# A change to a kernel

A Trainium2 kernel in raw Bass. Each change is traced through the code before it is run; then its result is given, and at the end why.

## The inputs

The reference program's inputs, by name, type and shape:

~~~text
L0_attn_x: float32 [1, 2048, 128]
L0_attn_Wq: float32 [16, 128, 64]
L0_attn_Wk: float32 [16, 128, 64]
L0_attn_Wv: float32 [16, 128, 64]
L0_attn_Wp: float32 [1024, 128]
L0_attn_bp: float32 [128]
L0_attn_rel_table: float32 [33, 16]
L0_ffn_w_gate: float32 [352, 128]
L0_ffn_w_up: float32 [352, 128]
L0_ffn_w_down: float32 [128, 352]
~~~

## The kernel

This version passes the check below. Parts that the changes do not touch are left out, as marked.

~~~python
from contextlib import ExitStack
import concourse.bass as bass
from concourse import mybir
F32 = mybir.dt.float32
F16 = mybir.dt.float16
BF16 = mybir.dt.bfloat16
I32 = mybir.dt.int32
ALU = mybir.AluOpType
ACT = mybir.ActivationFunctionType
AX = mybir.AxisListType
RMAX = bass.bass_isa.ReduceOp.max
P = 128
T = 2048
C = 128
H = 16
D = 64
I = 352
BLOCK = 16
MAX_REL = 16
NT = T // P
NC4 = T // 512
NCH = T // 256
BAND = P + MAX_REL
VW = 2 * D + 2
BIG = 2.0 ** 100
EPS = 1e-5
GROUPS = []
for _c in range(NCH):
    _tiles = [(j, 256) for j in range(2 * _c + 1)] + [(2 * _c + 1, 128)]
    for _a in range(0, len(_tiles), 4):
        GROUPS.append((_c, [(j, 256 * n, w) for n, (j, w) in enumerate(_tiles[_a:_a + 4])]))
NG = len(GROUPS)
LAST_GROUP = [max(g for g in range(NG) if GROUPS[g][0] == c) for c in range(NCH)]
def group_columns(g):
    _, tiles = GROUPS[g]
    return tiles[-1][1] + tiles[-1][2]
def band_regions(g):
    c, tiles = GROUPS[g]
    out = []
    for j, col, _ in tiles:
        if j == 2 * c:
            out.append((col, BAND, 0))
        if j == 2 * c + 1:
            out.append((col, P, 0))
        if j == 2 * c - 1:
            out.append((col, MAX_REL, P))
    return out
BANDED = [g for g in range(NG) if band_regions(g)]
N_BAND = sum(len(band_regions(g)) for g in range(NG))
def bands_through(g):
    return sum(len(band_regions(x)) for x in range(g + 1))
def max_items(tiles):
    items = [([(i, 512 * n, 512, 0)], [4 * i + n]) for i in tiles for n in range((i + 1) // 4)]
    items += [([(i, 512 * ((i + 1) // 4), 384, 0)], [4 * i + (i + 1) // 4]) for i in tiles if i % 4 == 2]
    for keys in (256, 128):
        pair = [i for i in tiles if (i + 1) % 4 == keys // P]
        items.append(([(i, 512 * ((i + 1) // 4), keys, keys * n) for n, i in enumerate(pair)],
                      [4 * i + (i + 1) // 4 for i in pair]))
    return items
NM0 = len(max_items(range(NT // 2)))
MAX_ITEMS = max_items(range(NT // 2)) + max_items(range(NT // 2, NT))
NM = len(MAX_ITEMS)
assert NM % 2 == 0
HI_LAG, LO_LAG, LAG = 2, 3, 4
NR = 5
MAX_AT = 2
PEEL = 6
POOL_LO = {g for g in range(NG) if g in (1, 3, 5, 7, 9, 11, 13, 15, 16, 17, 19)}
DVE_HI = {g for g in range(NG) if g in (2, 4, 8, 12, 14, 16, 18)}
def through(g, kind):
    return sum(1 for x in range(g + 1) if x in kind)
ACT_HI = {g for g in range(NG) if g not in DVE_HI}
DVE_LO = {g for g in range(NG) if g not in POOL_LO}
BANK_USES = {1: ("proj", 1, 3), 3: ("mb", 0, 2), 5: ("mb", 0, 3), 9: ("mb", 1, 0), 11: ("mb", 1, 1),
             14: ("proj", 2, 0), 17: ("proj", 2, 1), 19: ("proj", 2, 2)}
ODD_USES = {7: ("tr", 0, 0), 12: ("tr", 0, 1), 16: ("tr", 0, 2)}
EVEN_USES = {4: ("tr", -1, 3)}
ITEMS_AT = []
_n = 0
for _s in range(MAX_AT, MAX_AT + NG):
    _k = 1 if BANK_USES.get(_s % NG, ("",))[0] == "proj" else 2
    ITEMS_AT.append(list(range(_n, _n + _k)))
    _n += _k
assert _n == NM
PRE_ITEMS = ITEMS_AT[NG - MAX_AT][0]
def slot_items(u, heads):
    h, s = divmod(u, NG)
    head = h if s < MAX_AT else h + 1
    return [(head, n) for n in ITEMS_AT[(s - MAX_AT) % NG]] if head < heads else []
FIRST_USES = [("proj", 0, c) for c in range(NC4)] + [("mb", 0, 0), ("mb", 0, 1)] + [("proj", 1, c) for c in range(3)]
_after = {-1: [("proj", 0, 0)], 1: [("proj", 0, 1)], 3: [("proj", 0, 2)], 5: [("proj", 0, 3)], 11: [("bias", 0, 0)]}
for _n in range(PRE_ITEMS):
    _after.setdefault(12 + _n // 2 if _n < NM0 else 17 + 15 * (_n - NM0) // (PRE_ITEMS - NM0), []).append(("max", 0, _n))
for _v, _use in ((19, ("mb", 0, 0)), (21, ("mb", 0, 1)), (24, ("proj", 1, 0)), (27, ("proj", 1, 1)), (30, ("proj", 1, 2))):
    _after.setdefault(_v, []).append(_use)
PREPARATION = []
for _n in range(-1, 2 * NT):
    PREPARATION += ([("v", 0, _n)] if _n >= 0 else []) + _after.get(_n, [])
assert [e for e in PREPARATION if e[0] in ("proj", "mb")] == FIRST_USES
assert sum(e[0] == "max" for e in PREPARATION) == PRE_ITEMS
def bank_use(u, heads=10 ** 9):
    h, s = divmod(u, NG)
    kind, dh, c = {**BANK_USES, **(ODD_USES if h % 2 else EVEN_USES)}.get(s, (None, 0, 0))
    hh = h + dh
    if kind is None or hh < 0 or hh >= heads:
        return None
    return kind, hh, c
def use_before(u, heads):
    u -= 1
    while u >= 0 and not bank_use(u, heads):
        u -= 1
    return bank_use(u, heads) if u >= 0 else FIRST_USES[-1]
def layer_kernel(nc, x, wq, wk, wv, wp, bp, rel_table, w_gate, w_up, w_down, out):
    band_dram = nc.dram_tensor("band_scratch", (2, H, P * (BAND + 1)), F32, kind="Internal").ap()
    with ExitStack() as ctx:
        def sb(name, shape, dt=F32):
            return ctx.enter_context(nc.sbuf_tensor(name, shape, dt))
        def pb(name, cols):
            return ctx.enter_context(nc.psum_tensor(name, [P, cols], F32))
        def sem(name):
            return ctx.enter_context(nc.semaphore(name))
        st = [pb("scoresT0", 1024), pb("scoresT1", 1024)]
        mx = pb("max_scores", 1024)
        ov = pb("out_acc", 512)
        misc = pb("misc", 512)
        xb = sb("x_tokens", [P, NT, C])
        xt = sb("x_channels", [P, T])
        vo = sb("v_then_out", [P, H, NT * VW // 2])
        v16 = vo[:].rearrange("p h n -> p (h n)").bitcast(F16).rearrange("p (h t w) -> p h t w", h=H, w=VW)
        bias_factor = sb("bias_factor", [P, H, BAND])
        bias_max = sb("bias_max", [P, H, BAND], BF16)
        wqk = [sb(f"wqk{p}", [P, P]) for p in range(2)]
        vs = [sb(f"v_head{p}", [P, NT * VW], F16) for p in range(2)]
        t_hi = sb("qk_hi", [P, T], F16)
        t_lo = sb("qk_lo", [P, T], F16)
        ops = sb("score_operands", [P, 8, T], F16)
        ma = [ops[:, p, :] for p in (0, 1)]
        sa = [ops[:, 2 + p, :] for p in (0, 1)]
        mb = [ops[:, 4 + p, :] for p in (0, 1)]
        sc = [ops[:, 6 + p, :] for p in (0, 1)]
        pr = sb("probs", [P, NR, 1024])
        pp = sb("probs_parts", [P, 8, 1024], F16)
        ph = [pp[:, b, :] for b in range(4)]
        pl = [pp[:, 4 + b, :] for b in range(4)]
        on = sb("out_pair", [P, NT, P])
        mxp = sb("max_parts", [P, NT, 4])
        mxt = sb("max_tiles", [P, NT])
        m16 = sb("max16", [P, NT], F16)
        rden = sb("rden", [P, 2])
        id32 = sb("id32", [P, P])
        id16 = sb("id16", [P, P], F16)
        idb = sb("idb", [P, P], BF16)
        mask_t = sb("mask_keys", [P, P], BF16)
        mask_q = sb("mask_queries", [P, BAND], BF16)
        table = sb("table", [P, H])
        pick = sb("pick", [P, 2 * MAX_REL])
        bands = sb("bands", [P, 2 * MAX_REL])
        zeros = sb("zeros", [P, BAND + 1])
        stat = sb("stat", [P, 5])
        big = sb("largest", [P, 5])
        k8 = sb("scales", [P, 12])
        wraw = sb("w_raw", [P, 6 * C + I])
        wgu = sb("w_gate_up_t", [P, 2 * I])
        wd = sb("w_down_t", [P, 3, C])
        wp_sb = sb("wp", [P, H // 2, C])
        bp_sb = sb("bp", [P, C])
        amax = sb("amax", [P, 4 * I // BLOCK])
        qscale = sb("qscale", [P, 4 * I // BLOCK])
        qinv = sb("qinv", [P, 4 * I // BLOCK])
        bn = sb("bn", [P, 4, 6])
        mv = sb("mv", [P, 4, 2])
        ve = sb("variance_eps", [P, 4])
        rstd = sb("rstd", [P, 4])
        xmax, xscale, xinv = (sb(n, [P, 4 * C // BLOCK]) for n in ("x_amax", "x_qscale", "x_qinv"))
        s_q = k8[:, 0:1]
        e_scale = k8[:, 1:2]
        f_scale = k8[:, 2:3]
        s_v = k8[:, 3:4]
        un_v = k8[:, 4:5]
        pf = pr[:].rearrange("p a b -> p (a b)")
        hf = pp[:].rearrange("p a b -> p (a b)").bitcast(F32)
        of = ops[:].rearrange("p a b -> p (a b)").bitcast(F32)
        qa, qb, res, res2, xa = (pf[:, 0:1408], pf[:, 1408:2816], pf[:, 2816:3328], pf[:, 3328:3840], pf[:, 3840:4352])
        xbb = pf[:, 4352:4864]
        hid, hq, xq, yt = hf[:, 0:1408], hf[:, 1408:2816], hf[:, 2816:3328], hf[:, 3328:3840]
        hqt, xqt = of[:, 0:1536], of[:, 1536:2048]
        bands_in = pf[:, 0:H * BAND]
        wq_all, wk_all, wv_sb = (pf[:, H * BAND:H * BAND + H * D], pf[:, H * BAND + H * D:H * BAND + 2 * H * D], hf[:, 0:H * D])
        v_copy = [hf[:, H * D:H * D + 512], hf[:, H * D + 512:H * D + 1024]]
        v_bank = [st[0][:, 0:512], st[0][:, 512:1024], st[1][:, 0:512], st[1][:, 512:1024], ov[:, 0:512]]
        def ot(pair):
            v = vo[:].rearrange("p (q two) n -> p q (two n)", two=2)
            return v[:, bass.ds(pair, 1), 0:T].rearrange("p q n -> p (q n)")
        x_in, w_in, wv_in, t_in, small_in = sem("x_in"), sem("w_in"), sem("wv_in"), sem("t_in"), sem("small_in")
        consts = sem("consts")
        xt_ready, xt_done = sem("xt_ready"), sem("xt_done")
        stat_ready, big_ready, scales_ready = sem("stat_ready"), sem("big_ready"), sem("scales_ready")
        band_ps, band_row, zero_out, band_out, band_in = sem("band_ps"), sem("band_row"), sem("zero_out"), sem("band_out"), sem("band_in")
        bmax_ready, bfac_ready, xbp_ready = sem("bmax_ready"), sem("bfac_ready"), sem("xbp_ready")
        v_ready, v_hi, v_copied, v_lo, v_lo_pool = (sem(n) for n in ("v_ready", "v_hi", "v_copied", "v_lo", "v_lo_pool"))
        wquant, wt_ready, wt_done = sem("wquant"), sem("wt_ready"), sem("wt_done")
        dve = sem("dve_chain")
        w_loaded = [sem("w_loaded0"), sem("w_loaded1")]
        v_loaded = [sem("v_loaded0"), sem("v_loaded1")]
        proj_ready, qk_hi, qk_lo = sem("proj_ready"), sem("qk_hi_done"), sem("qk_lo_done")
        shuf = [sem(f"shuffled{c}") for c in range(2)]
        mx_filled, mx_reduced, m16_ready = sem("mx_filled"), sem("mx_reduced"), sem("m16_ready")
        mxt_ready = sem("mxt_ready")
        mb_ready, mb_done = sem("mb_ready"), sem("mb_done")
        st_ready, exp_done, hi_act, hi_dve = sem("st_ready"), sem("exp_done"), sem("hi_act"), sem("hi_dve")
        band_done, lo_dve, lo_pool = sem("band_done"), sem("lo_dve"), sem("lo_pool")
        pv_done, rden_ready, norm_done = sem("pv_done"), sem("rden_ready"), sem("norm_done")
        tr_ready, tr_done = sem("tr_ready"), sem("tr_done")
        out_sem = sem("out_sem")
        y_ps, y_sb, yt_ps, res_rd, var_rd, std_rd = (sem(n) for n in ("y_ps", "y_sb", "yt_ps", "res_rd", "var_rd", "std_rd"))
# ... lines 216 to 218 left out
        def at(i, h, per, k):
            return i * (2 * per) + (h * per + k)
        def held(eng, value):
            if not isinstance(value, int):
                eng.compute_val(value)
            return value
        def load_w(sp, i, h):
            p = h % 2
            for n, w in enumerate((wq, wk)):
                src = w[bass.ds(i * 2 + h, 1), :, :].rearrange("o c d -> (o c) d")
                sp.dma_start(wqk[p][:, D * n:D * n + D], src).then_inc(w_loaded[p], 16)
        def shuffle(sp, i, h, half):
            p = h % 2
            parts = held(sp, at(i, h, NC4, 2 * half + 2))
            free = held(sp, at(i, h - 1, NG, 0)) if h >= 2 else 0
            cols = slice(1024 * half, 1024 * half + 1024)
            sp.wait_ge(qk_lo, parts)
# ... lines 236 to 240 left out
            for dst, src in ((ma[p][0:D], t_hi[0:D]), (ma[p][D:P], t_hi[0:D]), (sa[p][D:P], t_lo[D:P]),
                             (mb[p][0:D], t_lo[0:D])):
                sp.dma_start(dst[:, cols], src[:, cols]).then_inc(shuf[half], 16)
        def load_v(sp, i, h):
            p = h % 2
            if h >= 2:
                sp.wait_ge(pv_done, at(i, h - 1, NG, 0))
            src = v16[:, bass.ds(i * 2 + h, 1), :, :].rearrange("p o t w -> p (o t w)")
            sp.dma_start(vs[p][:, :], src).then_inc(v_loaded[p], 16)
        def fetch(sp, i, h, more=True):
            shuffle(sp, i, h, 0)
            if more:
                sp.wait_ge(proj_ready, at(i, h - 1, NC4, NC4))
                load_w(sp, i, h + 1)
            shuffle(sp, i, h, 1)
            load_v(sp, i, h)
        def misc_free(pe, i, event):
            kind, h, c = event
            if kind == "proj":
                pe.wait_ge(qk_lo, at(i, h, NC4, c + 1))
            elif kind == "mb":
                pe.wait_ge(mb_done, at(i, h, NC4, c + 1))
            else:
                pe.wait_ge(tr_done, i * NC4 + ((h - 1) // 2 * NC4 + c + 1))
        def project(pe, i, h, c):
            p = h % 2
            pe.wait_ge(w_loaded[p], i * 32 + (h // 2 + 1) * 32)
            pe.matmul(misc[:, 0:512], wqk[p][:], xt[:, 512 * c:512 * c + 512], start=True, stop=True).then_inc(proj_ready, 1)
        def max_fill(pe, i, h, n):
            p = h % 2
            segs, _ = MAX_ITEMS[n]
            pe.wait_ge(shuf[0 if n < NM0 else 1], i * 160 + 80 * (h + 1))
            if h or n >= 2:
                pe.wait_ge(mx_reduced, at(i, h, NM, n - 1))
            bank = mx[:, 512 * (n % 2):512 * (n % 2) + 512]
            for t, key, keys, col in segs:
                end = (t + 1) * P
                own = key <= t * P < key + keys
                beside = not own and key <= t * P - MAX_REL < key + keys
                last = pe.matmul(bank[:, col:col + keys], ma[p][:, t * P:t * P + P], sa[p][:, key:key + keys],
                                 start=True, stop=not (own or beside))
                if own:
                    a = max(key, t * P - MAX_REL) if t else 0
                    b0 = a - (t * P - MAX_REL)
                    last = pe.matmul(bank[:, col + a - key:col + end - key], idb[:],
                                     bias_max[:, bass.ds(i * 2 + h, 1), b0:BAND].rearrange("p o n -> p (o n)"),
                                     start=False, stop=True)
                if beside:
                    a = t * P - MAX_REL
                    last = pe.matmul(bank[:, col + a - key:col + keys], idb[:],
                                     bias_max[:, bass.ds(i * 2 + h, 1), 0:MAX_REL].rearrange("p o n -> p (o n)"),
                                     start=False, stop=True)
            last.then_inc(mx_filled, 1)
        def spread_max(pe, i, h, c):
            pe.wait_ge(m16_ready, at(i, h, 2, c // 2 + 1))
            for n in range(4):
                t = 4 * c + n
                last = pe.matmul(misc[:, P * n:P * n + P], m16[:, t:t + 1].to_broadcast([P, P]), id16[:],
                                 start=True, stop=True)
            last.then_inc(mb_ready, 1)
        def scores(pe, i, h, g):
            p, b = h % 2, g % 2
            c, tiles = GROUPS[g]
            if h or g >= 2:
                pe.wait_ge(exp_done, at(i, h, NG, g - 1))
            pe.wait_ge(mb_done, at(i, h, NC4, c // 2 + 1))
            for j, col, w in tiles:
                q0 = 256 * c + 256 - w
                diagonal = j >= 2 * c
                o = st[b][:, col:col + w]
                keys = slice(j * P, j * P + P)
                pe.matmul(o, sa[p][:, keys], ma[p][:, q0:q0 + w], start=True, stop=False)
                last = pe.matmul(o, sc[p][:, keys], mb[p][:, q0:q0 + w], start=False, stop=not diagonal)
                if diagonal:
                    last = pe.matmul(st[b][:, col:col + P], idb[:], mask_t[:], start=False, stop=True)
            last.then_inc(st_ready, 1)
        def weigh(pe, i, h, g):
            p, b = h % 2, g % 4
            c, tiles = GROUPS[g]
            first = g == 0 or GROUPS[g - 1][0] != c
            if first:
                pe.wait_ge(v_loaded[p], i * 16 + (h // 2 + 1) * 16)
                if h or c:
                    pe.wait_ge(norm_done, at(i, h, NCH, c))
            kind, done = (POOL_LO, lo_pool) if g in POOL_LO else (DVE_LO, lo_dve)
            pe.wait_ge(done, at(i, h, len(kind), through(g, kind)))
            start = first
            for j, col, w in tiles:
                v_hi1 = vs[p][:, j * VW:j * VW + D + 1]
                v_low = vs[p][:, j * VW + D + 1:j * VW + 2 * D + 1]
                for n in range(w // P):
                    a = n + 2 - w // P
                    o = ov[:, a * (D + 1):a * (D + 1) + D + 1]
                    end = j == 2 * c + a
                    pe.matmul(o, ph[b][:, col + P * n:col + P * n + P], v_hi1, start=start, stop=False,
                              skip_group_check=True)
                    start = False
                    pe.matmul(o, pl[b][:, col + P * n:col + P * n + P], v_hi1, start=False, stop=end,
                              skip_group_check=True)
                    last = pe.matmul(o[:, 0:D], ph[b][:, col + P * n:col + P * n + P], v_low, start=False, stop=end,
                                     skip_group_check=True)
            last.then_inc(pv_done, 1)
        def turn_out(pe, i, h, c):
            pe.wait_ge(norm_done, at(i, h, NCH, 2 * c + 2))
            for n in range(4):
                last = pe.transpose(misc[:, P * n:P * n + P], on[:, 4 * c + n, :], id32[:])
            last.then_inc(tr_ready, 1)
        def qk_high(act, i, h, c):
            act.wait_ge(proj_ready, at(i, h, NC4, c + 1))
            if h:
                act.wait_ge(shuf[c // 2], i * 160 + 80 * h)
            act.activation(t_hi[:, 512 * c:512 * c + 512], misc[:, 0:512], ACT.Copy, scale=s_q).then_inc(qk_hi, 1)
        def keep_max(act, i, h, c):
            act.wait_ge(mb_ready, at(i, h, NC4, c + 1))
            if h:
                act.wait_ge(st_ready, at(i, h - 1, NG, 1))
            act.activation(mb[h % 2][D:P, 512 * c:512 * c + 512], misc[D:P, 0:512], ACT.Copy).then_inc(mb_done, 1)
        def keep_out(act, i, h, c):
            act.wait_ge(tr_ready, i * NC4 + ((h - 1) // 2 * NC4 + c + 1))
            act.activation(ot(i + (h - 1) // 2)[:, 512 * c:512 * c + 512], misc[:, 0:512], ACT.Copy).then_inc(tr_done, 1)
        def exps(act, i, h, g):
            act.wait_ge(st_ready, at(i, h, NG, g + 1))
            if h or g >= NR:
                act.wait_ge(pv_done, at(i, h, NG, g - NR + 1))
            n = group_columns(g)
            act.activation(pr[:, g % NR, 0:n], st[g % 2][:, 0:n], ACT.Exp, scale=e_scale).then_inc(exp_done, 1)
        def prob_high(eng, i, h, g):
            eng.wait_ge(exp_done, at(i, h, NG, g + 1))
            if h or g >= 4:
                eng.wait_ge(pv_done, at(i, h, NG, g - 3))
            if g in BANDED:
                eng.wait_ge(band_done, at(i, h, N_BAND, bands_through(g)))
            n = group_columns(g)
            if g in DVE_HI:
                eng.tensor_copy(ph[g % 4][:, 0:n], pr[:, g % NR, 0:n]).then_inc(hi_dve, 1)
            else:
                eng.activation(ph[g % 4][:, 0:n], pr[:, g % NR, 0:n], ACT.Copy).then_inc(hi_act, 1)
        def band(pool, i, h, g):
            if g not in BANDED:
                return
            probs = held(pool, at(i, h, NG, g + 1))
            for col, w, b0 in band_regions(g):
                o = pr[:, g % NR, col:col + w]
                f = bias_factor[:, bass.ds(i * 2 + h, 1), b0:b0 + w].rearrange("p o n -> p (o n)")
                pool.wait_ge(bfac_ready, 1)
                pool.wait_ge(exp_done, probs)
                pool.tensor_tensor(o, o, f, ALU.mult).then_inc(band_done, 1)
        def prob_low(eng, i, h, g, done):
            kind, hi = (DVE_HI, hi_dve) if g in DVE_HI else (ACT_HI, hi_act)
            eng.wait_ge(hi, at(i, h, len(kind), through(g, kind)))
            n = group_columns(g)
            eng.tensor_tensor(pl[g % 4][:, 0:n], pr[:, g % NR, 0:n], ph[g % 4][:, 0:n], ALU.subtract).then_inc(done, 1)
        def qk_low(v, i, h, c):
            v.wait_ge(qk_hi, at(i, h, NC4, c + 1))
            cols = slice(512 * c, 512 * c + 512)
            v.scalar_tensor_tensor(t_lo[:, cols], misc[:, 0:512], s_q, t_hi[:, cols], ALU.mult, ALU.subtract)\
                .then_inc(qk_lo, 1)
        def max_reduce(v, i, h, n):
            segs, outs = MAX_ITEMS[n]
            v.wait_ge(mx_filled, at(i, h, NM, n + 1))
            keys, a = segs[0][2], 512 * (n % 2)
            flat = mxp[:].rearrange("p t n -> p (t n)")
            if len(segs) == 1:
                dst, src = flat[:, outs[0]:outs[0] + 1], mx[:, a:a + keys]
            else:
                dst = flat[:, outs[0]:outs[1] + 1:outs[1] - outs[0]]
                src = mx[:, a:a + 2 * keys].rearrange("p (s k) -> p s k", k=keys)
            v.tensor_reduce(dst, src, AX.X, ALU.max).then_inc(mx_reduced, 1)
        def max_combine(v, i, h, half):
            rows = slice(NT // 2 * half, NT // 2 * half + NT // 2)
            v.wait_ge(mx_reduced, at(i, h, NM, NM if half else NM0))
            v.tensor_reduce(mxt[:, rows], mxp[:, rows, :], AX.X, ALU.max).then_inc(mxt_ready, 1)
            v.wait_ge(mxt_ready, at(i, h, 2, half + 1))
            if h:
                v.wait_ge(mb_ready, at(i, h - 1, NC4, 2 * half + 2))
            v.tensor_scalar(m16[:, rows], mxt[:, rows], 2.0 ** -21, None, ALU.mult).then_inc(m16_ready, 1)
        def normalise(v, i, h, c):
            v.wait_ge(pv_done, at(i, h, NG, LAST_GROUP[c] + 1))
            o = ov[:, 0:2 * (D + 1)].rearrange("p (a d) -> p a d", a=2)
            if h or c:
                v.wait_ge(norm_done, at(i, h, NCH, c))
            v.reciprocal(rden[:].rearrange("p (a o) -> p a o", o=1), o[:, :, D:D + 1]).then_inc(rden_ready, 1)
            v.wait_ge(rden_ready, at(i, h, NCH, c + 1))
            if h >= 2:
                v.wait_ge(tr_ready, i * NC4 + ((h - 2) // 2 * NC4 + c // 2 + 1))
            v.scalar_tensor_tensor(on[:, 2 * c:2 * c + 2, D * (h % 2):D * (h % 2) + D], o[:, :, 0:D], un_v,
                                   rden[:].rearrange("p (a o) -> p a o", o=1).to_broadcast([P, 2, D]),
                                   ALU.mult, ALU.mult).then_inc(norm_done, 1)
        def lagged(u, lag):
            return divmod(u - lag, NG)
        def slot(engine, eng, i, u, begin=0, end=10 ** 9):
            h, s = divmod(u, NG)
            heads = end // NG
            here = u < end
            old = lambda lag: begin <= u - lag < end
            use = bank_use(u, heads)
            items = slot_items(u, heads)
            if engine == "pe":
                if here:
                    scores(eng, i, h, s)
                if use:
                    misc_free(eng, i, use_before(u, heads))
                    {"proj": project, "mb": spread_max, "tr": turn_out}[use[0]](eng, i, use[1], use[2])
                for head, n in items[:1]:
                    max_fill(eng, i, head, n)
                for head, n in items[1:]:
                    max_fill(eng, i, head, n)
                if old(LAG):
                    weigh(eng, i, *lagged(u, LAG))
            elif engine == "act":
                if here:
                    exps(eng, i, h, s)
                if use:
                    {"proj": qk_high, "mb": keep_max, "tr": keep_out}[use[0]](eng, i, use[1], use[2])
                if old(HI_LAG) and (u - HI_LAG) % NG in ACT_HI:
                    prob_high(eng, i, *lagged(u, HI_LAG))
            elif engine == "pool":
                if old(LO_LAG) and (u - LO_LAG) % NG in POOL_LO:
                    prob_low(eng, i, *lagged(u, LO_LAG), lo_pool)
                if here:
                    band(eng, i, h, s)
            elif engine == "dve":
                if old(HI_LAG) and (u - HI_LAG) % NG in DVE_HI:
                    prob_high(eng, i, *lagged(u, HI_LAG))
                if old(LO_LAG) and (u - LO_LAG) % NG in DVE_LO:
                    prob_low(eng, i, *lagged(u, LO_LAG), lo_dve)
                for head, n in items[:1]:
                    max_reduce(eng, i, head, n)
                for head, n in items[1:]:
                    max_reduce(eng, i, head, n)
                if old(LAG):
                    hh, g = lagged(u, LAG)
                    if g in LAST_GROUP:
                        normalise(eng, i, hh, LAST_GROUP.index(g))
                if use and use[0] == "proj":
                    qk_low(eng, i, use[1], use[2])
                for head, n in items:
                    if n in (NM0 - 1, NM - 1):
                        max_combine(eng, i, head, n // (NM - 1))
        def steps(engine, eng):
            for u in range(PEEL):
                slot(engine, eng, 0, u)
            with eng.Fori(0, H // 2 - 1) as i:
                for u in range(PEEL, PEEL + 2 * NG):
                    slot(engine, eng, i, u)
            for u in range(PEEL, 2 * NG + LAG + 1):
                slot(engine, eng, H // 2 - 1, u, begin=0, end=2 * NG)
        def fp4(v, src, dst, a, b, n, link):
            scales = amax[:, 0:n // BLOCK], qscale[:, 0:n // BLOCK], qinv[:, 0:n // BLOCK]
            fp4_scales(v, src, *scales, n, link)
            link(fp4_divide(v, src, a, scales[2], n))
            fp4_round(v, a, b, n, link)
            return lambda: fp4_multiply(v, a, dst, scales[1], n)
        def blocks(t, n):
            return t[:, 0:n].rearrange("p (b e) -> p b e", e=BLOCK)
        def wide(t, n):
            return t.rearrange("p (b o) -> p b o", o=1).to_broadcast([P, n // BLOCK, BLOCK])
        def fp4_scales(v, src, most, scale, inverse, n, link):
            link(v.tensor_reduce(most, blocks(src, n), AX.X, ALU.max, apply_absolute_value=True))
            link(v.tensor_scalar(scale, most, 1.0 / 6.0, 1e-12, ALU.mult, ALU.max))
            link(v.reciprocal(most, scale))
            link(v.tensor_scalar(inverse, most, 1.0 - 2.0 ** -22, None, ALU.mult))
        def fp4_divide(eng, src, a, inverse, n):
            return eng.tensor_tensor(blocks(a, n), blocks(src, n), wide(inverse, n), ALU.mult)
        def fp4_round(v, a, b, n, link):
            link(v.tensor_scalar(b[:, 0:n].bitcast(I32), a[:, 0:n].bitcast(I32), 0x7F800000, None, ALU.bitwise_and))
            link(v.tensor_scalar(b[:, 0:n], b[:, 0:n], 1.0, 1.5 * 2.0 ** 22, ALU.max, ALU.mult))
            link(v.tensor_tensor(a[:, 0:n], a[:, 0:n], b[:, 0:n], ALU.add))
            link(v.tensor_tensor(a[:, 0:n], a[:, 0:n], b[:, 0:n], ALU.subtract))
        def fp4_multiply(eng, a, dst, scale, n):
            return eng.tensor_tensor(blocks(dst, n), blocks(a, n), wide(scale, n), ALU.mult)
        NH = 2 * I
        def tile_pair(t, k):
            return t[:, NH * k:NH * k + NH]
        def half_scale(t, k):
            return t[:, NH // BLOCK * k:NH // BLOCK * (k + 1)]
        CONSTS_1 = 18
        block = ctx.enter_context(nc.Block())
        @block.sync
        def _(sp):
            sp.dma_start(xb[:], x[0].rearrange("(t p) c -> p t c", p=P)).then_inc(x_in, 16)
            sp.dma_start(wq_all.rearrange("c (h d) -> c h d", h=H), wq.rearrange("h c d -> c h d")).then_inc(w_in, 16)
            sp.dma_start(wk_all.rearrange("c (h d) -> c h d", h=H), wk.rearrange("h c d -> c h d")).then_inc(w_in, 16)
            sp.dma_start(wv_sb.rearrange("c (h d) -> c h d", h=H), wv.rearrange("h c d -> c h d")).then_inc(wv_in, 16)
            load_w(sp, 0, 0)
            load_w(sp, 0, 1)
            sp.wait_ge(consts, 1)
            rows = band_dram.rearrange("s h (p c) -> s h p c", c=BAND + 1)
            tiles = band_dram[:, :, 0:P * BAND].rearrange("s h (p c) -> s h p c", c=BAND)
            sp.dma_start(rows.rearrange("s h p c -> p (s h) c"),
                         zeros[:].rearrange("p (o c) -> p o c", o=1).to_broadcast([P, 2 * H, BAND + 1])).then_inc(zero_out, 16)
            sp.wait_ge(zero_out, 16)
            sp.wait_ge(band_row, 1)
            for s in range(2):
                vals = bands[0:H, MAX_REL * s:MAX_REL * s + MAX_REL].rearrange("h (o e) -> h o e", o=1)
                sp.dma_start(rows[s, :, :, s:s + MAX_REL], vals.to_broadcast([H, P, MAX_REL])).then_inc(band_out, 16)
            sp.wait_ge(band_out, 32)
            sp.dma_start(bias_factor[:], tiles[0].rearrange("h p c -> p h c")).then_inc(band_in, 16)
            sp.dma_start(bands_in.rearrange("p (h c) -> p h c", h=H),
                         tiles[1].rearrange("h p c -> p h c")).then_inc(band_in, 16)
            shuffle(sp, 0, 0, 0)
            shuffle(sp, 0, 0, 1)
            sp.wait_ge(v_lo, NT)
            sp.wait_ge(v_lo_pool, NT)
            load_v(sp, 0, 0)
            fetch(sp, 0, 1)
            with sp.Fori(0, H // 2 - 2) as i:
                fetch(sp, i, 2)
                fetch(sp, i, 3)
            fetch(sp, H // 2 - 2, 2)
            fetch(sp, H // 2 - 2, 3, more=False)
            o = out[0].rearrange("(q t p) c -> q p t c", p=P, t=4)
            for c in range(NC4):
                sp.wait_ge(fin_rd, c + 1)
                sp.dma_start(o[c], res2.rearrange("p (t c) -> p t c", t=4)).then_inc(out_sem, 16)
            sp.wait_ge(out_sem, 16 * NC4)
        @block.gpsimd
        def _(pool):
            pool.memset(zeros[:], 0.0).then_inc(consts, 1)
            pool.memset(id32[:], 0.0).then_inc(consts, 1)
            pool.wait_ge(consts, 2)
            pool.affine_select(out=id32[:], in_=id32[:], compare_op=ALU.not_equal, fill=1.0, base=0,
                               pattern=[[-1, P]], channel_multiplier=1).then_inc(consts, 1)
            pool.memset(pick[:], 0.0).then_inc(consts, 1)
            pool.memset(stat[:], 0.0).then_inc(consts, 1)
            pool.wait_ge(consts, 5)
            pool.affine_select(out=pick[:, 0:MAX_REL], in_=pick[:, 0:MAX_REL], compare_op=ALU.not_equal, fill=1.0,
                               base=-MAX_REL, pattern=[[1, MAX_REL]], channel_multiplier=1).then_inc(consts, 1)
            pool.wait_ge(consts, 6)
            pool.affine_select(out=pick[:, MAX_REL:], in_=pick[:, MAX_REL:], compare_op=ALU.not_equal, fill=1.0,
                               base=-1, pattern=[[-1, MAX_REL]], channel_multiplier=1).then_inc(consts, 1)
            pool.wait_ge(consts, 7)
            pool.affine_select(out=pick[:], in_=pick[:], compare_op=ALU.not_equal, fill=-1.0, base=0,
                               pattern=[[0, 2 * MAX_REL]], channel_multiplier=1).then_inc(consts, 1)
            pool.tensor_copy(idb[:], id32[:]).then_inc(consts, 1)
            pool.tensor_copy(id16[:], id32[:]).then_inc(consts, 1)
            pool.memset(mask_t[:], 0.0).then_inc(consts, 1)
            pool.memset(mask_q[:], 0.0).then_inc(consts, 1)
            pool.wait_ge(consts, 12)
            pool.affine_select(out=mask_t[:], in_=mask_t[:], compare_op=ALU.is_ge, fill=-BIG, base=0,
                               pattern=[[1, P]], channel_multiplier=-1).then_inc(consts, 1)
            pool.affine_select(out=mask_q[:], in_=mask_q[:], compare_op=ALU.is_ge, fill=-BIG, base=MAX_REL,
                               pattern=[[-1, BAND]], channel_multiplier=1).then_inc(consts, 1)
            pool.memset(mxp[:], -BIG).then_inc(consts, 1)
            pool.memset(wraw[:], 0.0).then_inc(consts, 1)
            pool.memset(v16[:, :, :, D:D + 1], 1.0).then_inc(consts, 1)
            pool.memset(v16[:, :, :, VW - 1:VW], 0.0).then_inc(consts, 1)
            pool.wait_ge(stat_ready, 5)
            pool.partition_all_reduce(big[:], stat[:], P, RMAX).then_inc(big_ready, 1)
            pool.wait_ge(big_ready, 1)
            for p in range(2):
                pool.memset(sc[p][D:P, :], -(2.0 ** 15)).then_inc(consts, 1)
            pool.wait_ge(xt_ready, NC4)
            pool.wait_ge(consts, CONSTS_1 + 2)
            pool.wait_ge(small_in, 48)
            pool.tensor_tensor(xb[:], xb[:], bp_sb[:].rearrange("p (o c) -> p o c", o=1).to_broadcast([P, NT, C]),
                               ALU.add).then_inc(xbp_ready, 1)
            for t in range(NT):
                pool.wait_ge(v_copied, t + 1)
                pool.tensor_tensor(v16[:, 8:16, t, D + 1:2 * D + 1], v_copy[t % 2].rearrange("p (h d) -> p h d", d=D),
                                   v16[:, 8:16, t, 0:D], ALU.subtract).then_inc(v_lo_pool, 1)
            pool.wait_ge(bfac_ready, 1)
            steps("pool", pool)
            for c in range(NC4):
                for k in range(2):
                    pool.wait_ge(hscale_rd, 2 * c + k + 1)
                    fp4_divide(pool, tile_pair(hid, k), tile_pair(qa, k), half_scale(qinv, k), NH).then_inc(ha_rd, 1)
                for k in range(2):
                    pool.wait_ge(hr_rd, 2 * c + k + 1)
                    if c:
                        pool.wait_ge(hqt_ps, 2 * c)
                    fp4_multiply(pool, tile_pair(qa, k), tile_pair(hq, k), half_scale(qscale, k), NH).then_inc(hq_rd, 1)
        @block.scalar
        def _(act):
            act.dma_start(table[0:2 * MAX_REL + 1, :], rel_table).then_inc(small_in, 16)
            act.dma_start(bp_sb[:], bp.rearrange("(o c) -> o c", o=1).to_broadcast([P, C])).then_inc(small_in, 16)
# ... lines 617 to 627 left out
            for kind, h, n in PREPARATION:
                if kind == "proj":
                    qk_high(act, 0, h, n)
                elif kind == "mb":
                    keep_max(act, 0, h, n)
                elif kind == "bias":
# ... lines 634 to 647 left out
            def keep_y(c):
                act.wait_ge(y_ps, c + 1)
                if c:
                    act.wait_ge(yt_ps, c)
                act.activation(yt, misc[:, 0:512], ACT.Copy).then_inc(y_sb, 1)
            def root(n):
                act.wait_ge(var_rd, n)
                act.activation(rstd[:], ve[:], ACT.Sqrt).then_inc(std_rd, 1)
            def silu(c, t):
                act.wait_ge(gu_ps, 4 * c + t + 1)
                if c:
                    act.wait_ge(ha_rd, 2 * c - 1 + t // 2)
                act.activation(hid[:, I * t:I * t + I], st[t % 2][:, 0:I], ACT.Silu).then_inc(silu_rd, 1)
            def keep_hid(c, k):
                act.wait_ge(hqt_ps, 2 * c + k + 1)
                if c and k == 0:
                    act.wait_ge(z_ps, c)
                for n in range(2):
                    act.activation(hqt[:, 512 * n + 256 * k:512 * n + 256 * k + 256], mx[:, 256 * n:256 * n + 256], ACT.Copy)
                act.activation(hqt[0:rest, 1024 + 256 * k:1024 + 256 * k + 256], mx[0:rest, 512:768], ACT.Copy)\
                    .then_inc(hqt_rd, 1)
# ... lines 669 to 694 left out
        def _(pe):
# ... lines 696 to 711 left out
            for kind, h, n in PREPARATION:
                if kind == "v":
                    t, half = divmod(n, 2)
                    if n >= 5:
                        pe.wait_ge(*((v_copied, (n - 5) // 2 + 1) if (n - 5) % 2 else (v_lo, (n - 5) // 2 + 1)))
                    pe.matmul(v_bank[n % 5], xt[:, P * t:P * t + P], wv_sb[:, 512 * half:512 * half + 512],
                              start=True, stop=True).then_inc(v_ready, 1)
                elif kind == "bias":
                    pe.wait_ge(bmax_ready, 1)
                elif kind == "max":
                    max_fill(pe, 0, h, n)
                else:
                    if last_use:
                        misc_free(pe, 0, last_use)
                    last_use = (kind, h, n)
                    {"proj": project, "mb": spread_max}[kind](pe, 0, h, n)
            pe.wait_ge(consts, CONSTS_1 + 2)
            pe.wait_ge(v_lo, NT)
# ... lines 730 to 734 left out
            def attend(c):
                if c:
                    pe.wait_ge(res_rd, c)
                for k in range(H // 2):
                    last = pe.matmul(misc[:, 0:512], wp_sb[:, k, :],
                                     vo[:].rearrange("p (a two) n -> p a (two n)", two=2)[:, k, 512 * c:512 * c + 512],
                                     start=(k == 0), stop=(k == H // 2 - 1))
                last.then_inc(y_ps, 1)
            def turn_y(c):
                pe.wait_ge(y_sb, c + 1)
                for n in range(4):
                    last = pe.transpose(misc[:, P * n:P * n + P], yt[:, P * n:P * n + P], id32[:])
                last.then_inc(yt_ps, 1)
            def gate_up(c, t):
                b = st[t % 2]
                if 4 * c + t >= 2:
                    pe.wait_ge(hid_rd, 4 * c + t - 1)
                pe.matmul(b[:, 0:I], xqt[:, P * t:P * t + P], wgu[:, 0:I], start=True, stop=True)
                pe.matmul(b[:, 512:512 + I], xqt[:, P * t:P * t + P], wgu[:, I:2 * I], start=True, stop=True)\
                    .then_inc(gu_ps, 1)
            def turn_hid(c, k):
                pe.wait_ge(hq_rd, 2 * c + k + 1)
                if k or c:
                    pe.wait_ge(hqt_rd, 2 * c + k)
                for n in range(3):
                    rows = min(P, I - P * n)
                    for t in range(2):
                        a = I * (2 * k + t) + P * n
                        last = pe.transpose(mx[0:rows, 256 * n + P * t:256 * n + P * t + P], hq[:, a:a + rows], id32[:])
                last.then_inc(hqt_ps, 1)
            attend(0)
            pe.wait_ge(wquant, 1)
            for n in range(3):
                for t in range(3):
                    w = min(P, I - P * t)
                    if n < 2:
                        last = pe.transpose(st[n][:, P * t:P * t + w], hq[0:w, C * (3 * n + t):C * (3 * n + t) + C],
                                            id32[0:w, 0:w])
                    else:
                        last = pe.transpose(mx[0:w, P * t:P * t + P], hq[:, 6 * C + P * t:6 * C + P * t + w], id32[:])
                last.then_inc(wt_ready, 1)
# ... lines 776 to 805 left out
        def _(v):
            n_links = [0]
            def link(ins):
                n_links[0] += 1
                ins.then_inc(dve, 1)
                v.wait_ge(dve, n_links[0])
            v.wait_ge(consts, 5)
            v.wait_ge(x_in, 16)
            v.tensor_reduce(stat[:, 0:1], xb[:].rearrange("p t c -> p (t c)"), AX.X, ALU.max,
                            apply_absolute_value=True).then_inc(stat_ready, 1)
            v.wait_ge(w_in, 32)
            v.tensor_reduce(stat[:, 1:2], wq_all, AX.X, ALU.max, apply_absolute_value=True).then_inc(stat_ready, 1)
            v.tensor_reduce(stat[:, 2:3], wk_all, AX.X, ALU.max, apply_absolute_value=True).then_inc(stat_ready, 1)
            v.wait_ge(wv_in, 16)
            v.tensor_reduce(stat[:, 4:5], wv_sb, AX.X, ALU.max, apply_absolute_value=True).then_inc(stat_ready, 1)
            v.wait_ge(small_in, 48)
            v.tensor_reduce(stat[0:2 * MAX_REL + 1, 3:4], table[0:2 * MAX_REL + 1, :], AX.X, ALU.max,
                            apply_absolute_value=True).then_inc(stat_ready, 1)
            v.wait_ge(band_ps, 1)
            v.tensor_copy(bands[0:H, :], misc[0:H, 0:2 * MAX_REL]).then_inc(band_row, 1)
            v.wait_ge(big_ready, 1)
            floor, bound, inv = k8[:, 5:6], k8[:, 6:8], k8[:, 8:10]
            link(v.tensor_scalar(floor, big[:, 3:4], 2.0 / C, 1.0 / C, ALU.mult, ALU.max))
            link(v.scalar_tensor_tensor(bound[:, 0:1], big[:, 1:2], big[:, 0:1], floor, ALU.mult, ALU.max))
            link(v.scalar_tensor_tensor(bound[:, 1:2], big[:, 2:3], big[:, 0:1], floor, ALU.mult, ALU.max))
            link(v.reciprocal(inv, bound))
            link(v.tensor_scalar(s_q[0:D], inv[0:D, 0:1], 2.0 ** 15 / C, None, ALU.mult))
# ... lines 833 to 838 left out
            link(v.scalar_tensor_tensor(vb, big[:, 4:5], 1.0, big[:, 0:1], ALU.mult, ALU.mult))
            link(v.tensor_scalar(vb, vb, 1e-30, None, ALU.max))
            link(v.tensor_scalar(un_v, vb, C / 2.0 ** 15, None, ALU.mult))
            link(v.reciprocal(vi, vb))
            v.tensor_scalar(s_v, vi, 2.0 ** 15 / C, None, ALU.mult).then_inc(scales_ready, 1)
            v.wait_ge(scales_ready, 1)
            for kind, h, n in PREPARATION:
                if kind == "proj":
                    qk_low(v, 0, h, n)
                elif kind == "bias":
                    v.wait_ge(band_in, 32)
                    v.wait_ge(consts, 14)
                    v.scalar_tensor_tensor(bias_max[:], bands_in.rearrange("p (h c) -> p h c", h=H), f_scale,
                                           mask_q[:].rearrange("p (o c) -> p o c", o=1).to_broadcast([P, H, BAND]),
                                           ALU.mult, ALU.add).then_inc(bmax_ready, 1)
                elif kind == "max":
                    if n == 0:
                        v.wait_ge(consts, 15)
                    max_reduce(v, 0, h, n)
                    if n == NM0 - 1:
                        max_combine(v, 0, h, 0)
                elif kind == "v" and n % 2 == 0:
                    t, half = divmod(n, 2)
                    if n == 0:
# ... lines 863 to 889 left out
            for c in range(NC4 + 1):
# ... lines 891 to 909 left out
                if c < NC4:
                    for k in range(2):
# ... lines 912 to 915 left out
                        v.wait_ge(hid_rd, 4 * c + 2 * k + 2)
                        if c and k == 0:
                            v.wait_ge(hq_rd, 2 * c)
                        fp4_scales(v, tile_pair(hid, k), half_scale(amax, k), half_scale(qscale, k), half_scale(qinv, k), NH, link)
# ... lines 920 to 927 left out
_INS = ['L0_attn_x', 'L0_attn_Wq', 'L0_attn_Wk', 'L0_attn_Wv', 'L0_attn_Wp', 'L0_attn_bp', 'L0_attn_rel_table',
        'L0_ffn_w_gate', 'L0_ffn_w_up', 'L0_ffn_w_down']
_OUTS = [((1, T, C), 'float32')]
def kernel(**inputs):
# ... lines 932 to 937 left out
    for name in _INS:
        a = _np.ascontiguousarray(inputs[name])
        arrays[f"in_{name}_dram"] = a
        args.append(nc.dram_tensor(f"in_{name}_dram", a.shape, _mybir.dt.from_np(a.dtype), kind="ExternalInput").ap())
    for i, (shape, dtype) in enumerate(_OUTS):
        dt = _mybir.dt.from_np(_np.dtype(dtype))
        args.append(nc.dram_tensor(f"out_{i}_dram", shape, dt, kind="ExternalOutput").ap())
# ... lines 945 to 949 left out
~~~

## The check

Each version is built for the chip and then run in the instruction-level simulator with its race detector on. The run must end, and the outputs must be finite and agree with the reference within bounds. A version can fail by a data race, a semaphore race, a deadlock, NaN or inf, wrong values, a read of memory that it has not written, or a refusal by the build. The simulator fills memory that was never written with NaN and refuses most reads of bytes that still belong to an earlier tile.

## Change 1, to the kernel above

~~~diff
--- before.py
+++ after.py
@@ -64,25 +64,21 @@
 HI_LAG, LO_LAG, LAG = 2, 3, 4
 NR = 5
 MAX_AT = 2
-PEEL = 6
-POOL_LO = {g for g in range(NG) if g in (1, 3, 5, 7, 9, 11, 13, 15, 16, 17, 19)}
-DVE_HI = {g for g in range(NG) if g in (2, 4, 8, 12, 14, 16, 18)}
+PEEL = 7
+POOL_LO = {0, 1, 2, 4, 6, 7, 8, 9, 10, 12, 13, 15, 16, 17, 19}
+DVE_HI = {0, 2, 4, 5, 8, 9, 12, 15, 16, 17, 19}
 def through(g, kind):
     return sum(1 for x in range(g + 1) if x in kind)
 ACT_HI = {g for g in range(NG) if g not in DVE_HI}
 DVE_LO = {g for g in range(NG) if g not in POOL_LO}
-BANK_USES = {1: ("proj", 1, 3), 3: ("mb", 0, 2), 5: ("mb", 0, 3), 9: ("mb", 1, 0), 11: ("mb", 1, 1),
-             14: ("proj", 2, 0), 17: ("proj", 2, 1), 19: ("proj", 2, 2)}
-ODD_USES = {7: ("tr", 0, 0), 12: ("tr", 0, 1), 16: ("tr", 0, 2)}
-EVEN_USES = {4: ("tr", -1, 3)}
-ITEMS_AT = []
-_n = 0
-for _s in range(MAX_AT, MAX_AT + NG):
-    _k = 1 if BANK_USES.get(_s % NG, ("",))[0] == "proj" else 2
-    ITEMS_AT.append(list(range(_n, _n + _k)))
-    _n += _k
-assert _n == NM
-PRE_ITEMS = ITEMS_AT[NG - MAX_AT][0]
+BANK_USES = {1: ("proj", 1, 3), 4: ("mb", 0, 2), 6: ("mb", 0, 3), 10: ("mb", 1, 0), 11: ("mb", 1, 1),
+             14: ("proj", 2, 0), 18: ("proj", 2, 1), 19: ("proj", 2, 2)}
+ODD_USES = {7: ("tr", 0, 0), 13: ("tr", 0, 1), 16: ("tr", 0, 2)}
+EVEN_USES = {5: ("tr", -1, 3)}
+ITEM_COUNTS = [1, 2, 2, 1, 1, 2, 2, 2, 2, 3, 2, 2, 2, 2, 2, 2, 0, 2, 2, 2]
+ITEMS_AT = [list(range(sum(ITEM_COUNTS[:k]), sum(ITEM_COUNTS[:k + 1]))) for k in range(NG)]
+assert sum(ITEM_COUNTS) == NM
+PRE_ITEMS = sum(ITEM_COUNTS[:NG - MAX_AT])
 def slot_items(u, heads):
     h, s = divmod(u, NG)
     head = h if s < MAX_AT else h + 1
@@ -438,15 +434,15 @@
             if engine == "pe":
                 if here:
                     scores(eng, i, h, s)
+                for head, n in items[:1]:
+                    max_fill(eng, i, head, n)
                 if use:
                     misc_free(eng, i, use_before(u, heads))
                     {"proj": project, "mb": spread_max, "tr": turn_out}[use[0]](eng, i, use[1], use[2])
-                for head, n in items[:1]:
-                    max_fill(eng, i, head, n)
+                if old(LAG):
+                    weigh(eng, i, *lagged(u, LAG))
                 for head, n in items[1:]:
                     max_fill(eng, i, head, n)
-                if old(LAG):
-                    weigh(eng, i, *lagged(u, LAG))
             elif engine == "act":
                 if here:
                     exps(eng, i, h, s)
@@ -462,21 +458,20 @@
             elif engine == "dve":
                 if old(HI_LAG) and (u - HI_LAG) % NG in DVE_HI:
                     prob_high(eng, i, *lagged(u, HI_LAG))
+                for head, n in items[:1]:
+                    max_reduce(eng, i, head, n)
+                if old(LAG) and (u - LAG) % NG in LAST_GROUP:
+                    hh, g = lagged(u, LAG)
+                    normalise(eng, i, hh, LAST_GROUP.index(g))
                 if old(LO_LAG) and (u - LO_LAG) % NG in DVE_LO:
                     prob_low(eng, i, *lagged(u, LO_LAG), lo_dve)
-                for head, n in items[:1]:
-                    max_reduce(eng, i, head, n)
                 for head, n in items[1:]:
                     max_reduce(eng, i, head, n)
-                if old(LAG):
-                    hh, g = lagged(u, LAG)
-                    if g in LAST_GROUP:
-                        normalise(eng, i, hh, LAST_GROUP.index(g))
-                if use and use[0] == "proj":
-                    qk_low(eng, i, use[1], use[2])
                 for head, n in items:
                     if n in (NM0 - 1, NM - 1):
                         max_combine(eng, i, head, n // (NM - 1))
+                if use and use[0] == "proj":
+                    qk_low(eng, i, use[1], use[2])
         def steps(engine, eng):
             for u in range(PEEL):
                 slot(engine, eng, 0, u)
~~~

### Trace

1. Hunks in order.
 - Constants: `PEEL` 6 to 7; new `POOL_LO` (15 groups) and `DVE_HI` (11), which move work among ACT, DVE and Pool and change counts on `hi_act`, `hi_dve`, `lo_dve`, `lo_pool`.
 - `BANK_USES`, `ODD_USES`, `EVEN_USES`: slots of the `misc` bank users move; the last transpose goes from slot 4 to slot 5.
 - `ITEM_COUNTS`, `ITEMS_AT`, `PRE_ITEMS`: when the `mx` bank fills are issued.
 - PE slot order: first fill before the `misc` use, `weigh` before later fills.
 - DVE slot order: first reduce, `normalise`, `prob_low`, other reduces, `max_combine`, `qk_low`.

2. Group numbers. Chunks c=0..7 have 2, 4, ..., 16 tiles in fours, so 1,1,2,2,3,3,4,4 groups: `NG` = 20, and `LAST_GROUP` = [0,1,3,5,8,11,15,19]. `NM0` = 6+2+1+1 = 10, the second half has 22+2+1+1 = 26, so `NM` = 36. Running sums of `ITEM_COUNTS` are 1,3,5,6,7,9,11,13,15,18,20,22,24,26,28,30,30,32,34,36. The assert on 36 holds and `PRE_ITEMS` = 32.

3. Does the preparation still place every item? For n=31, 17+15*21//22 = 31, inside `range(-1, 2 * NT)`. Item 9 lands at 16, before the "mb" use at 19. Items 32..35 go to slots 0 and 1 of head 0, so `PRE_ITEMS` meets them without a gap; the assert on it holds.

4. Is each maximum ready for its `misc` use? Item 9 is in k=6, slot 8, so DVE raises `m16_ready` for the first half there; `spread_max` of the next head sits at slots 10 and 11. Item 35 is at slot 1; its spreads are at 4 and 6. Group 6 (c=4) needs `mb_done` 3, and ACT makes it in slot 4; group 12 (c=6) needs 4, made in slot 6. These close.

5. Could the triple at k=9 (slot 11, items 15,16,17) lock up? `max_fill` 17 waits `mx_reduced` for 16 items, so item 15 must be reduced. DVE reduces 15 early in the slot. DVE then runs `normalise(u-4)`, which waits `pv_done` from a `weigh` that PE now issues before fills 16 and 17. That weigh needs lows made in slot u-1. No cycle.

6. Probability buffers. `weigh` waits `through(g, kind)` counts with `len(kind)` recomputed from the new sets, and `prob_low` does the same on the high counters. `prob_high` waits `pv_done` of g-4, which protects both `ph` and, through the high counter, `pl`. `pr` has five slots: `exps` waits `pv_done` of g-5, whose weigh followed its `prob_low`. Group 5 is high and low on DVE, and `eng.wait_ge(hi, ...)` is still issued. Closed.

7. Is `PEEL` 7 enough for the `if h or ...` guards? In the loop u runs 7..46. At u=7, `exps` has g=7, `prob_high` g=5, `weigh` g=3 with c=2; all those guards emit. The "mb" uses at 4 and 6 of head 0 fall in the peel; in the loop they appear at u=44 and 46 with h=2, so `if h` emits. Good.

8. Do two `misc` uses collide? Slots {1,4,6,10,11,14,18,19} against odd {7,13,16} and even {5}: disjoint. Readiness of transposes: c=0 needs chunk 1 normalised at slot 5, used at 7; c=1 needs chunk 3 at slot 9, used at 13; c=2 needs chunk 5 at slot 15, used at 16; c=3 needs chunk 7 at slot 23, used at 25, which is slot 5 of the next head.

9. Does that last transpose exist for every pair? `EVEN_USES = {5: ("tr", -1, 3)}` fires at u = 5 (hh = -1, None) and u = 45 (hh = 1). The loop, i = 0..6, covers u = 7..46, so pairs 0..6 get it. The tail, for i = 7, is `for u in range(PEEL, 2 * NG + LAG + 1)`, which is range(7, 45): the last u is 44. The old slot 4 gave u=44, exactly the last trip. The new slot 5 gives u=45, which the tail never visits. That line is untouched by the diff.

10. Who else could supply it? In the tail `bank_use(44, 2)` is slot 4, `("mb", 0, 2)` with hh=2 >= heads, None. So for pair 7, PE issues `turn_out` for c = 0,1,2 only (u = 27, 33, 36), and ACT's `keep_out` matches. `tr_ready` and `tr_done` end at 7*4+3 = 31 rather than 32. The columns 1536..2047 of `ot(7)` are never written with the output; those bytes retain the earlier V data of heads 14 and 15.

11. Consequence. `attend` reads all eight pairs with `vo[...][:, k, 512 * c:512 * c + 512]` and writes `misc` through PE. ACT writes both `vo` and reads `misc` in `keep_out`, so PE needs an ACT completion before it: the engines run independently and order only through semaphores, as the Trainium skill says in its architecture overview. The lines just before `attend`, where such a wait belongs, are left out. The passing run raised `tr_done` to 32; a wait for all transposes there would stay at 31 for ever, PE would stop, then ACT on `y_ps`, DVE, and SP on `fin_rd`. If instead that wait asked for less, `attend(3)` would multiply stale V bits by `wp_sb` and give wrong results in the last 512 tokens.

12. Remaining place: `qk_low` after `max_combine`. In slot 1 the combine needs items 34 and 35, filled by PE in the same slot without any wait on that `qk_low`; `misc_free` refers to the preceding use. PE reaches its next `misc` use in slot 4. No cycle.

13. Weighing. The reordering and sets hold together; the one fault is certain on every schedule: the last pair's fourth transpose is dropped because u=45 lies beyond the tail. A wait for the full transpose count before the output projection is the likely form, so a hang is forecast first, with wrong values as the alternative.

Verdict before the run: it deadlocks (chance of passing: 4 in 100).

### Result

The version deadlocked.

~~~text
DeadlockException: Deadlock detected!
simulate(): machine quiescent with 19 timeline(s) still parked — deadlock:
  core 0 I-1679: parked on SemWait { wait: SyncWait { sync_type: semaphore, id: 156, ant_name: Some("y_ps"), wait_mode: sem_ge_imm, wait_value: Some(1), wait_reg: None }, receive_overhead_ns: 8 }
  core 0 I-227: parked on SemWait { wait: SyncWait { sync_type: semaphore, id: 175, ant_name: Some("fin_rd"), wait_mode: sem_ge_imm, wait_value: Some(1), wait_reg: None }, receive_overhead_ns: 0 }
  core 0 I-5622: parked on SemWait { wait: SyncWait { sync_type: semaphore, id: 154, ant_name: Some("tr_done"), wait_mode: sem_ge_imm, wait_value: Some(32), wait_reg: None }, receive_overhead_ns: 12 }
  core 0 I-7014: parked on SemWait { wait: SyncWait { sync_type: semaphore, id: 154, ant_name: Some("tr_done"), wait_mode: sem_ge_imm, wait_value: Some(32), wait_reg: None }, receive_overhead_ns: 11 }
[cut]
~~~

## Trying a fix

Steps 9 and 10 found it: the tail stops at u=44, but `EVEN_USES` slot 5 needs u=45. Two instructions are parked on `tr_done` 32 against a supply of 31; `y_ps` 1 and `fin_rd` 1 follow. The tail needs one more slot; slot 4 now holds "mb".

~~~diff
--- before.py
+++ after.py
@@ -479,5 +479,5 @@
                 for u in range(PEEL, PEEL + 2 * NG):
                     slot(engine, eng, i, u)
-            for u in range(PEEL, 2 * NG + LAG + 1):
+            for u in range(PEEL, 2 * NG + LAG + 2):
                 slot(engine, eng, H // 2 - 1, u, begin=0, end=2 * NG)
         def fp4(v, src, dst, a, b, n, link):
~~~

At u=45 the tail gives only PE's `turn_out` and ACT's `keep_out` for pair 7, c=3; no scores, items or `weigh` remain. `use_before` finds u=36, so `misc_free` asks `tr_done` 31, already supplied, and `norm_done` comes from the normalise at u=43. The count reaches 32. The remaining risk is a race or wrong values in the reordered slots that the hang hid; the recounted guards and counts make that unlikely. Chance of passing: 88 in 100.

The patched version passed the check.

The pass confirms that the one added trip supplies the missing transpose and that nothing hidden behind the hang shows in the simulator; the patched version was not run on a chip. It cures the fault and gives up no part of the change. The two waits for `tr_done` 32 and the increments of `fin_rd` stand in left-out lines, so that `y_ps` 1 and `fin_rd` 1 follow is inferred. `LAG + 2` still matches slot 5 by hand, so a later slot would need it raised again.

## Why change 1 failed

The deciding rule, from the code: on a semaphore that only they raise, as `tr_done` here, peel, loop and tail together must issue at least as many increments as a wait asks for. Before the change the rule held because `EVEN_USES` named slot 4: the last `weigh` comes at u=43, and the tail's one further trip, u=44, issued the last transpose. A chip would hang too, since no instruction supplies the missing increment; not run.

The trace in hindsight. Steps 9 and 10 decided it.

One detail in step 10 is false: the bytes "retain the earlier V data of heads 14 and 15". A head of `vo` spans `NT * VW // 2` = 1040 columns, so columns 1536..2047 of the last pair lie within head 15 alone.

Two smaller details are also false, without effect on the forecast. In step 5, DVE runs no `normalise` in slot 11, since group 11 - 4 = 7 is not in `LAST_GROUP`; there is still no cycle. In step 7, `weigh` at g=3 does not reach its `if h or c` guard, since group 2 is the first of chunk 2; the guards of `exps` and `prob_high` do emit.

Step 11 rested on left-out lines for the wait before `attend` and offered wrong values as the alternative. The awaited value in the message settles that doubt in favour of the hang. The pass of the patched version, whose only difference is the tail's range, agrees with the closings of steps 3 to 8 and 12 as far as the simulator goes.

To carry over. When a schedule table moves work to a later slot in a software-pipelined loop, recompute the epilogue's last trip against the latest slot that still has work for the last pass, and compare the increments that all passes issue on a semaphore with the largest count that any wait on it asks for.
